# A change to a kernel

A Trainium2 kernel in Tile for eight cores. Each change is traced through the code before it is run; then its result is given, and at the end why.

## The inputs

From the reference program:

~~~python
kernel_name = 'mk_prb_d1_jaxref_r2_8f5806'
_drawn_inputs = setup_float32
def setup_float32(seed: int=0):
    np.random.seed(seed)
    _w = jnp.asarray
    def _L0_attn_setup():
        import jax, jax.numpy as jnp
        import numpy as np
        D_MODEL = 512
        N_HEADS = 64
        D_HEAD = D_MODEL // N_HEADS
        B = 2
        S = 1024
        def _xavier(key, fan):
            lim = np.sqrt(6.0 / (2 * fan)).astype(np.float32)
            return jax.random.uniform(key, (fan, fan), dtype=jnp.float32, minval=-lim, maxval=lim)
        key = jax.random.key(0)
        ks = jax.random.split(key, 9)
        blim = 1.0 / np.sqrt(D_MODEL)
        def bias(k):
            return jax.random.uniform(k, (D_MODEL,), dtype=jnp.float32, minval=-blim, maxval=blim)
        return {'x': jax.random.normal(ks[0], (B, S, D_MODEL), dtype=jnp.float32), 'Wq': _xavier(ks[1], D_MODEL), 'bq': bias(ks[2]), 'Wk': _xavier(ks[3], D_MODEL), 'bk': bias(ks[4]), 'Wv': _xavier(ks[5], D_MODEL), 'bv': bias(ks[6]), 'Wo': _xavier(ks[7], D_MODEL), 'bo': jnp.zeros((D_MODEL,), dtype=jnp.float32), 'beta': jnp.zeros((1,), dtype=jnp.float32)}
    _L0_attn_in = _L0_attn_setup()
    def _L0_ffn_setup():
        import jax, jax.numpy as jnp
        import numpy as np
        FP8_MAX = 448.0
        key = jax.random.key(0)
        k_x, k_w, k_b = jax.random.split(key, 3)
        B, S, IN, OUT = (4, 4096, 512, 512)
        x = jax.random.normal(k_x, (B, S, IN), dtype=jnp.float32)
        w_fp32 = jax.random.normal(k_w, (OUT, IN), dtype=jnp.float32)
        weight_fp8 = w_fp32.astype(jnp.float8_e4m3fn).astype(jnp.float32)
        bias = jax.random.normal(k_b, (OUT,), dtype=jnp.float32)
        input_scale = jnp.ones((1,), dtype=jnp.float32)
        weight_scale = jnp.ones((1,), dtype=jnp.float32)
        return {'x': x, 'weight_fp8': weight_fp8, 'bias': bias, 'input_scale': input_scale, 'weight_scale': weight_scale}
    _L0_ffn_in = _L0_ffn_setup()
    _d = {'L0_attn_x': _L0_attn_in['x'], 'L0_attn_Wq': _L0_attn_in['Wq'], 'L0_attn_bq': _L0_attn_in['bq'], 'L0_attn_Wk': _L0_attn_in['Wk'], 'L0_attn_bk': _L0_attn_in['bk'], 'L0_attn_Wv': _L0_attn_in['Wv'], 'L0_attn_bv': _L0_attn_in['bv'], 'L0_attn_Wo': _L0_attn_in['Wo'], 'L0_attn_bo': _L0_attn_in['bo'], 'L0_attn_beta': _L0_attn_in['beta'], 'L0_ffn_weight_fp8': _L0_ffn_in['weight_fp8'], 'L0_ffn_bias': _L0_ffn_in['bias'], 'L0_ffn_input_scale': _L0_ffn_in['input_scale'], 'L0_ffn_weight_scale': _L0_ffn_in['weight_scale']}
    _x0 = _d['L0_attn_x']
    _d['L0_attn_x'] = jax.random.normal(jax.random.fold_in(jax.random.key(0), 1), (4, 2048, 512), dtype=_x0.dtype)
    del _x0
    return _d
def setup_float32(seed=0):
    import zlib
    import numpy as np
    out = dict(_drawn_inputs(seed))
    spreads = {'L0_attn_bo': (0.0, 0.8)}
    factors = {'L0_attn_Wq': 8.0,
     'L0_attn_bq': 24.819,
     'L0_attn_Wk': 8.0,
     'L0_attn_bk': 27.858,
     'L0_attn_Wv': 8.0,
     'L0_attn_bv': 8.0,
     'L0_attn_Wo': 8.0}
    for name, (base, spread) in spreads.items():
        noise = np.random.default_rng([zlib.crc32(name.encode()), seed]).standard_normal(out[name].shape)
        drawn = base * np.exp(spread * noise) if base else spread * noise
        out[name] = jnp.asarray(drawn.astype(out[name].dtype))
    for name, factor in factors.items():
        out[name] = (out[name] * factor).astype(out[name].dtype)
    return out
def setup_inputs():
    return {k: jnp.asarray(v).astype(jnp.bfloat16) for k, v in setup_float32(0).items()}
~~~

## The kernel

This version passes the check below.

~~~python
import ml_dtypes
import numpy as np
import concourse.bass as bass
from concourse import mybir
from concourse.libnrt import (
    PhysicalAddress,
    get_dma_mask_from_physical,
    logical_to_physical_core_id,
)
BF = mybir.dt.bfloat16
F32 = mybir.dt.float32
OP = mybir.AluOpType
AF = mybir.ActivationFunctionType
ET = mybir.EngineType
AX = mybir.AxisListType
U16 = mybir.dt.uint16
def input_shard_spec():
    return {"L0_attn_x": (("core_a", "core_b"), "hbm", None)}
def _consts():
    p = np.arange(128)
    t = np.zeros((128, 820), np.float32)
    head = (p[:, None] // 8) % 4
    t[:, 0:4] = head == np.arange(4)[None]
    t[:, 4:148] = (p[:, None] // 8) == (np.arange(144) // 9)[None]
    t[:, 148:180] = np.arange(32)[None] >= (p[:, None] % 32)
    t[:, 180:308] = np.eye(128)
    t[:, 308:820] = -1.0 * ((p[:, None] % 64) == (np.arange(512) // 8)[None])
    return t.astype(ml_dtypes.bfloat16)
def _peer(arm, rank):
    core = arm.logical - arm.logical % 8 + rank
    phys = logical_to_physical_core_id(core, arm.node_id_4)
    pa = PhysicalAddress.from_phys(phys, node_id=arm.node_id_4)
    return pa, get_dma_mask_from_physical(arm.pa.phys, pa.phys)
def _mask_between(arm, src, dst):
    base = arm.logical - arm.logical % 8
    s = logical_to_physical_core_id(base + src, arm.node_id_4)
    d = logical_to_physical_core_id(base + dst, arm.node_id_4)
    return get_dma_mask_from_physical(s, d)
def kernel(tc, ins, outs):
    from contextlib import ExitStack
    nc = tc.nc
    x = ins["L0_attn_x"]
    W = {n: ins["L0_attn_W" + n] for n in "qkvo"}
    W["f"] = ins["L0_ffn_weight_fp8"]
    out = outs[0]
    NB = 8
    V, A, G, PE = nc.vector, nc.scalar, nc.gpsimd, nc.tensor
    def bc(ap, shape):
        return ap.broadcast_to(shape)
    es = ExitStack()
    with es:
        P1 = es.enter_context(tc.tile_pool(name="p1", bufs=1))
        Q2 = es.enter_context(tc.tile_pool(name="q2", bufs=2))
        PT = es.enter_context(tc.tile_pool(name="pt", bufs=1, space=bass.MemoryType.PSUM))
        PW = es.enter_context(tc.tile_pool(name="pw", bufs=1, space=bass.MemoryType.PSUM))
        PX = es.enter_context(tc.tile_pool(name="px", bufs=1, space=bass.MemoryType.PSUM))
        PS = es.enter_context(tc.tile_pool(name="ps", bufs=3, space=bass.MemoryType.PSUM))
        PO = es.enter_context(tc.tile_pool(name="po", bufs=1, space=bass.MemoryType.PSUM))
        K2 = es.enter_context(tc.tile_pool(name="k2", bufs=2))
        K3 = es.enter_context(tc.tile_pool(name="k3", bufs=3))
        ph1 = ExitStack()
        R1 = ph1.enter_context(tc.tile_pool(name="r1", bufs=1))
        R2 = ph1.enter_context(tc.tile_pool(name="r2", bufs=2))
        R3 = ph1.enter_context(tc.tile_pool(name="r3", bufs=3))
        es.enter_context(tc.manual_schedule())
        x_sb = P1.tile([128, NB, 512], BF, name="x_sb")
        xr = x.rearrange("o (b p) d -> p (o b) d", p=128)
        WT = {n: P1.tile([128, 4, 512], BF, name="wt_" + n) for n in "kqvfo"}
        def load_x(eng, b, n):
            eng.dma_start(x_sb[:, b : b + n, :], xr[:, b : b + n, :])
        def load_w(n):
            nc.sync.dma_start_transpose(WT[n][:], W[n][:, :])
        table = nc.inline_tensor(_consts(), name="ctab")
        cst = P1.tile([128, 820], BF, name="cst")
        def load_cst(eng, c0, c1):
            eng.dma_start(cst[:, c0:c1], table[:, c0:c1])
        load_x(nc.sync, 0, 1)
        load_w("k")
        load_x(A, 1, 1)
        load_cst(G, 180, 308)
        load_w("q")
        load_cst(nc.sync, 308, 820)
        load_cst(nc.sync, 0, 180)
        load_x(nc.sync, 4, 2)
        load_x(nc.sync, 6, 2)
        load_w("v")
        mask4 = P1.tile([128, 4], F32, name="mask4")
        smask = cst[:, 4:148]
        causal = cst[:, 148:180]
        ident = cst[:, 180:308]
        headneg = cst[:, 308:820]
        warm = P1.tile([128, 1], F32, name="warm")
        ones = P1.tile([1, 128], BF, name="ones")
        mhalf = P1.tile([128, 2], F32, name="mhalf")
        zero = P1.tile([128, 512], BF, name="zero")
        V.memset(warm[:], 0.0)
        V.memset(zero[:], 0.0)
        V.memset(ones[:], 1.0)
        V.memset(mhalf[:], -0.5)
        first = P1.tile([1, 128], BF, name="first")
        V.memset(first[:], 0.0)
        V.memset(first[:, 0:1], -1.0)
        A.activation(warm[:], warm[:], AF.Exp)
        load_x(A, 2, 2)
        idle = PW.tile([128, 512], F32, name="w")
        def spin(n, idle=idle):
            for _ in range(n):
                PE.matmul(idle[:], zero[:, 0:128], zero[:], start=True, stop=True)
        rows = R1.tile([1, 3, 512], BF, name="rows")
        for i, n in enumerate("kqv"):
            G.dma_start(rows[:, i, :], ins["L0_attn_b" + n][:].unsqueeze(0))
        scal = P1.tile([128, 4], BF, name="scal")
        for i, n in enumerate(("L0_attn_beta", "L0_ffn_input_scale", "L0_ffn_weight_scale")):
            G.dma_start(scal[:, i : i + 1], ins[n][:].unsqueeze(0).broadcast_to([128, 1]))
        be = P1.tile([128, 1], F32, name="be")
        sw = P1.tile([128, 1], F32, name="sw")
        rin = P1.tile([128, 1], F32, name="rin")
        rbc = R1.tile([128, 2, 512], BF, name="rbc")
        crow = P1.tile([128, 512], F32, name="crow")
        vbd = [P1.tile([128, 2, 4, 4, 144], BF, name=f"vbd{i}") for i in range(2)]
        carry = P1.tile([128, 4, 72], BF, name="carry")
        csend = P1.tile([128, 4, 72], BF, name="csend")
        out_sb = x_sb
        mv = P1.tile([128, NB, 2], F32, name="mv")
        st6 = P1.tile([128, NB, 6], F32, name="st6")
        pk = P1.tile([128, NB, 2], F32, name="pk")
        pky = P1.tile([128, NB, 2], F32, name="pky")
        vep = P1.tile([128, NB], F32, name="vep")
        MAG = float(1.5 * 2 ** 14)
        xnT, xqT, qT, kT, xns, xqs = {}, {}, {}, {}, {}, {}
        def stats(b):
            V.bn_stats(st6[:, b, :], x_sb[:, b, :])
            V.bn_aggr(mv[:, b, :], st6[:, b, :])
        def scales(b):
            bs = slice(b, b + 2)
            V.tensor_scalar(vep[:, bs], mv[:, bs, 1], 1e-5, None, OP.add)
            G.tensor_tensor(pk[:, bs, 0], vep[:, bs], mhalf[:], OP.pow)
        def offsets_g(b):
            bs = slice(b, b + 2)
            G.tensor_tensor(pk[:, bs, 1], mv[:, bs, 0], pk[:, bs, 0], OP.mult)
            G.tensor_scalar(pk[:, bs, 1], pk[:, bs, 1], -1.0, None, OP.mult)
        def center(b):
            A.activation(xns[b // 2][:, b % 2, :], x_sb[:, b, :], AF.Identity, bias=pk[:, b, 1:2], scale=pk[:, b, 0:1])
            G.memset(xns[b // 2][:, b % 2, 0:1], 1.0)
        def quick(b):
            xn = xns[b // 2][:, b % 2, :]
            V.tensor_scalar(xn, x_sb[:, b, :], mv[:, b, 0:1], pk[:, b, 0:1], OP.subtract, OP.mult)
            V.memset(xn[:, 0:1], 1.0)
        def new_xn(pr):
            xns[pr] = R2.tile([128, 2, 512], BF, name="xn")
            xnT[pr] = R3.tile([128, 2, 4, 128], BF, name="xnT")
        def flip_xn(pr):
            nc.sync.dma_start_transpose(xnT[pr][:].rearrange("p b k t -> p (b k) t"), xns[pr][:].rearrange("p b d -> p (b d)"))
        ys = {}
        def quant(b):
            if b % 2 == 0:
                ys[b // 2] = R2.tile([128, 2, 512], F32, name="y")
            A.activation(ys[b // 2][:, b % 2, :], x_sb[:, b, :], AF.Identity, bias=pky[:, b, 1:2], scale=pky[:, b, 0:1])
        def quant_steps():
            for pr in range(4):
                xqs[pr] = R2.tile([128, 2, 512], BF, name="xq")
                xq = xqs[pr][:].rearrange("p b d -> p (b d)")
                hi = ys[pr][:].rearrange("p b d -> p (b d)").bitcast(U16).rearrange("p (n two) -> p n two", two=2)[:, :, 1]
                V.tensor_scalar(xq.bitcast(U16), hi, 8.0, None, OP.add)
                yield
                V.tensor_scalar(xq.bitcast(U16), xq.bitcast(U16), 0xFFF0, None, OP.bitwise_and)
                yield
                V.tensor_scalar(xq, xq, MAG, MAG, OP.add, OP.subtract)
                yield
                V.tensor_scalar(xq, xq, 448.0, -448.0, OP.min, OP.max)
                flip_to(xqT, xqs, "xqT", pr, (0, 1))
                yield
        steps = quant_steps()
        def requant(n):
            for _ in range(n):
                next(steps)
        acc = PO.tile([128, 2, 512], F32, name="o")
        acx = PX.tile([128, 512], F32, name="x")
        wbs, fps = {}, {"k": acx[:], "q": acc[:, 1, :], "v": acc[:, 0, :]}
        def fold_row(n):
            PE.matmul(fps[n], ones[:], WT[n][0:1, 0, :], start=True, stop=True, skip_group_check=True)
            wbs[n] = R2.tile([128, 512], BF, name="wb")
            A.copy(wbs[n][:], fps[n])
        def fold_bias(i, n):
            PE.matmul(fps[n], first[:], rows[:, i, :], start=False, stop=True, skip_group_check=True)
        def fold_sub(n):
            for k in range(1, 4):
                V.tensor_tensor(WT[n][:, k, :], WT[n][:, k, :], wbs[n][:], OP.subtract)
            V.tensor_tensor(WT[n][:, 0, :], WT[n][:, 0, :], fps[n], OP.subtract)
        v_sb = P1.tile([128, NB, 4, 16, 9], BF, name="v_sb")
        sall = P1.tile([128, NB, 4, 2, 72], BF, name="sall")
        run = acc[:, 0, 0:288].rearrange("p (g e) -> p g e", e=72)
        loc = acc[:, 1, 0:288].rearrange("p (g e) -> p g e", e=72)
        late = []
        kx, qx, kps, qps, ms, mTs, zs = {}, {}, {}, {}, {}, {}, {}
        def proj(n, b):
            ps = PS.tile([128, 512], F32, name="s")
            for k in (1, 2, 3, 0):
                PE.matmul(ps[:], xnT[b // 2][:, b % 2, k, :], WT[n][:, k, :], start=(k == 1), stop=(k == 0), skip_group_check=True)
            return ps
        def peak_k(b):
            ms[b] = K3.tile([128, 128], BF, name="m")
            V.tensor_reduce(ms[b][:, 0:64], kps[b][:].rearrange("p (h d) -> p h d", d=8), AX.X, OP.max)
        def peak_q(b):
            V.tensor_reduce(ms[b][:, 64:128], qps[b][:].rearrange("p (h d) -> p h d", d=8), AX.X, OP.max)
        def turn(b):
            mps = PT.tile([128, 128], BF, name="t")
            PE.transpose(mps[:], ms[b][:], ident)
            mTs[b] = K3.tile([128, 128], BF, name="mT")
            A.copy(mTs[b][:], mps[:])
        kq, kqT = {}, {}
        def KX(b):
            return kq[b][:, 0, :] if b >= NB - 2 else kx[b // 2][:, b % 2, :]
        def QX(b):
            return kq[b][:, 1, :] if b >= NB - 2 else qx[b // 2][:, b % 2, :]
        def KT(b):
            return kqT[b][:, 0, :, :] if b >= NB - 2 else kT[b // 2][:, b % 2, :, :]
        def QT(b):
            return kqT[b][:, 1, :, :] if b >= NB - 2 else qT[b // 2][:, b % 2, :, :]
        def expo(b):
            pr, j = b // 2, b % 2
            if b >= NB - 2:
                kq[b] = P1.tile([128, 2, 512], BF, name=f"kq{b}")
            elif j == 0:
                kx[pr] = K3.tile([128, 2, 512], BF, name="kx")
                qx[pr] = K2.tile([128, 2, 512], BF, name="qx")
            PE.matmul(kps[b][:], mTs[b][0:64, :], headneg[0:64, :], start=False, stop=True, skip_group_check=True)
            PE.matmul(qps[b][:], mTs[b][64:128, :], headneg[64:128, :], start=False, stop=True, skip_group_check=True)
            A.activation(KX(b), kps[b][:], AF.Exp, scale=be[:])
        def expo_q(b):
            A.activation(QX(b), qps[b][:], AF.Exp, scale=be[:])
        def sums(b):
            k3 = KX(b).rearrange("p (h d) -> p h d", d=8)
            if b == NB - 1:
                zs[b] = K2.tile([128, 16, 4], F32, name="z1")
                V.tensor_reduce(zs[b][:].rearrange("p a h -> p (a h)"), k3, AX.X, OP.add)
                return
            z4 = K2.tile([128, 64, 4], F32, name="z4")
            z2 = K2.tile([128, 64, 2], F32, name="z2")
            zs[b] = K2.tile([128, 16, 4], F32, name="z1")
            G.tensor_tensor(z4[:], k3[:, :, 0:4], k3[:, :, 4:8], OP.add)
            G.tensor_tensor(z2[:], z4[:, :, 0:2], z4[:, :, 2:4], OP.add)
            G.tensor_tensor(zs[b][:].rearrange("p a h -> p (a h)"), z2[:, :, 0], z2[:, :, 1], OP.add)
        def invert(b):
            with nc.allow_low_precision(reason="one weight per key, in numerator and denominator alike"):
                V.reciprocal(v_sb[:, b, :, :, 8], zs[b][:].rearrange("p a h -> p h a"))
        vps = {}
        def project_v(b, ks):
            if ks[0] == 1:
                vps[b] = PW.tile([128, 64, 8], F32, name="w")
            for k in ks:
                PE.matmul(vps[b][:].rearrange("p (h a) d -> p h a d", h=4), xnT[b // 2][:, b % 2, k, :], WT["v"][:, k, :].rearrange("p (a h d) -> p h a d", h=4, d=8), start=(k == 1), stop=(k == 0))
        def values(b):
            vv = v_sb[:, b, :, :, :].rearrange("p h a e -> p (h a) e")
            V.tensor_tensor(vv[:, :, 0:8], vps[b][:], bc(vv[:, :, 8:9], [128, 64, 8]), OP.mult)
        def states(b, js):
            for j in js:
                n = 64 * j + 64
                for g in range(4):
                    for u in range(2):
                        a = 4 * g + 2 * u
                        rr = slice(64 * u, 64 * u + 64)
                        dst = (run if j else late[0] if b == NB - 1 else loc)[rr, g, :]
                        st = g == 0 and (b == 0 or j == 0)
                        PE.matmul(dst.rearrange("p (i h e) -> p i h e", i=2, h=4), KX(b)[0:n, 32 * a : 32 * a + 64], v_sb[0:n, b, :, a : a + 2, :].rearrange("p h i e -> p i h e"), start=st, stop=True, skip_group_check=True)
        def keep_run(b):
            A.copy(sall[:, b + 1, :, 1, :] if b < NB - 1 else csend[:], run)
        def keep(b):
            A.copy(sall[:, b, :, 0, :], late[0] if b == NB - 1 else loc)
        def flip_to(d, s, nm, pr, js):
            if 0 in js:
                d[pr] = P1.tile([128, 2, 4, 128], BF, name=f"{nm}{pr}")
            sl = slice(js[0], js[-1] + 1)
            nc.sync.dma_start_transpose(d[pr][:, sl, :, :].rearrange("p b k t -> p (b k) t"), s[pr][:, sl, :].rearrange("p b d -> p (b d)"))
        def flip(b):
            pr, j = b // 2, b % 2
            if b >= NB - 2:
                kqT[b] = P1.tile([128, 2, 4, 128], BF, name=f"kqT{b}")
                nc.sync.dma_start_transpose(kqT[b][:].rearrange("p b k t -> p (b k) t"), kq[b][:].rearrange("p b d -> p (b d)"))
                return
            if j == 0:
                return
            js = (0, 1)
            flip_to(kT, kx, "kT", pr, js)
            flip_to(qT, qx, "qT", pr, js)
        PD = es.enter_context(tc.tile_pool(name="pd", bufs=1, space=bass.MemoryType.DRAM))
        vd = [PD.tile([256, 576], BF, name=f"vd{i}") for i in range(4)]
        def drain(pr):
            nc.sync.dma_start(vd[pr][:].rearrange("(b p) f -> p b f", p=128), v_sb[:, 2 * pr : 2 * pr + 2, :, :, :].rearrange("p b h a e -> p b (h a e)"))
        def fill(pr):
            t = vbd[pr % 2]
            for h in range(4):
                nc.sync.dma_start(
                    t[32 * h : 32 * h + 32, :, :, h, :].rearrange("p b j f -> p (b j) f"),
                    vd[pr][:].rearrange("(q s) (h f) -> h s q f", s=32, f=144)[h],
                )
        pts, kbds = {}, {}
        def widen(b, hs, eng=V):
            pr, pj = b // 2, b % 2
            if b not in kbds:
                kbds[b] = Q2.tile([128, 16, 4, 32], BF, name="kbd")
            for h in hs:
                src = KT(b).rearrange("p g (j s) -> p (g j) s", s=32)
                if eng is A:
                    A.activation(kbds[b][:, :, h, :], src, AF.Copy, scale=mask4[:, h : h + 1])
                else:
                    eng.tensor_scalar(kbds[b][:, :, h, :], src, mask4[:, h : h + 1], None, OP.mult)
        tops = {}
        def extend(eng, b):
            eng.tensor_tensor(sall[:, b, :, 1, :], sall[:, b, :, 1, :], carry[:], OP.add)
            eng.tensor_tensor(sall[:, b, :, 0, :], sall[:, b, :, 0, :], sall[:, b, :, 1, :], OP.add)
        def tidy(b):
            tops[b] = Q2.tile([128, 8, 2, 72], BF, name="top")
            f = sall[:, b, :, :, :].rearrange("p g j e -> p (g j) e")
            V.tensor_tensor(tops[b][:], bc(f.unsqueeze(2), [128, 8, 2, 72]), bc(smask.rearrange("p (u e) -> p u e", u=2).unsqueeze(1), [128, 8, 2, 72]), OP.mult)
        def scores(b, half, spare=False):
            pr, pj = b // 2, b % 2
            if half == 0:
                pts[b] = [Q2.tile([128, 4, 192], BF, name=f"pt{i}") for i in range(4)]
            sc = [PS.tile([128, 2, 192], F32, name="s") if i < 3 else PX.tile([128, 2, 192], F32, name="x") for i in range(4) if not (spare and i == 2)]
            if spare:
                sc.insert(2, PT.tile([128, 2, 192], F32, name="t"))
            for g in range(2 * half, 2 * half + 2):
                for j in range(4):
                    c0 = 96 * (j // 2) + 64 * (j % 2)
                    nq = 64 - 32 * (j % 2)
                    for i in range(4):
                        rr = slice(32 * i, 32 * i + 32)
                        PE.matmul(sc[i][:, g % 2, c0 : c0 + nq], kbds[b][rr, 4 * g + j, :, :].rearrange("p h s -> p (h s)"), QT(b)[rr, g, 32 * j : 32 * j + nq], start=True, stop=True)
            return sc
        def pour(b, sc, i, half, eng=A):
            dst = pts[b][i][:, 2 * half : 2 * half + 2, :]
            if eng is A:
                A.copy(dst, sc[i][:])
            else:
                eng.tensor_copy(dst, sc[i][:])
        def gate(b, i, g0, g1, eng):
            d = pts[b][i][:, g0:g1, :].rearrange("p g (r c s) -> p (g r) c s", r=2, c=3)[:, :, 0:3:2, :]
            m = bc(causal.unsqueeze(1).unsqueeze(1), [128, 2 * (g1 - g0), 2, 32])
            eng.tensor_tensor(d, d, m, OP.mult)
        def local(b, ob, first):
            pr, pj = b // 2, b % 2
            for w in range(2):
                for i in range(4):
                    for g in range(4):
                        a = 4 * g + i
                        for r in range(2):
                            j = 2 * r + w
                            c0, nq = 96 * r + 64 * w, 64 - 32 * w
                            PE.matmul(ob[32 * j : 32 * j + nq, g // 2, 144 * (g % 2) + 36 * i : 144 * (g % 2) + 36 * i + 36].rearrange("p (h e) -> p h e", e=9), pts[b][i][:, g, c0 : c0 + nq], vbd[pr % 2][:, pj, j, :, 9 * a : 9 * a + 9], start=(first and g % 2 == 0 and i == 0 and w == 0), stop=True, skip_group_check=True)
        def past(b, ob, first):
            pr, pj = b // 2, b % 2
            top = tops[b][:].rearrange("p (g j) u e -> p g j (u e)", g=4)
            for g in range(4):
                for h in range(2):
                    cs = slice(64 * h, 64 * h + 64)
                    PE.matmul(ob[cs, g // 2, 144 * (g % 2) : 144 * (g % 2) + 144], QT(b)[:, g, cs], top[:, g, 1 - h, :], start=(first and g % 2 == 0), stop=True, skip_group_check=True, tile_position=(0, 64 * h))
        def normalize(b, ob):
            o_sb = Q2.tile([128, 4, 128], BF, name="o_sb")
            rd = Q2.tile([128, 2, 32], F32, name="rd")
            of = ob[:, :, 0:288].rearrange("p u (q e) -> p u q e", e=9)
            V.reciprocal(rd[:], of[:, :, :, 8])
            for u in range(2):
                V.tensor_tensor(
                    o_sb[:, 2 * u : 2 * u + 2, :].rearrange("p g (q d) -> p (g q) d", d=8),
                    of[:, u, :, 0:8],
                    bc(rd[:, u, :].unsqueeze(2), [128, 32, 8]), OP.mult)
            return o_sb
        def ffn(b):
            if b < NB - 2:
                fo = [(PW.tile([128, 512], F32, name="w"), 0, 512)]
            else:
                fo = [(PW.tile([128, 256], F32, name="w"), 0, 256), (PS.tile([128, 256], F32, name="s"), 256, 512)]
            for f, c0, c1 in fo:
                ffn_part(b, f, c0, c1)
            return fo
        def ffn_part(b, f, c0, c1):
            for k in range(4):
                PE.matmul(f[:], xqT[b // 2][:, b % 2, k, :], WT["f"][:, k, c0:c1], start=(k == 0), stop=False, skip_group_check=True)
            if b >= NB - 2:
                PE.matmul(f[:], ident, xc[:, b, c0:c1], start=False, stop=False, skip_group_check=True)
        def turn_o(b, o_sb):
            tps = PT.tile([128, 4, 128], BF, name="t")
            for g in range(4):
                PE.transpose(tps[:, g, :], o_sb[:, g, :], ident)
            oT = Q2.tile([128, 4, 128], BF, name="oT")
            for u in range(2):
                A.copy(oT[:, 2 * u : 2 * u + 2, :], tps[:, 2 * u : 2 * u + 2, :])
            return oT
        def finish(b, fo, oT):
            for f, c0, c1 in fo:
                for k in range(4):
                    PE.matmul(f[:], oT[:, k, :], WT["o"][:, k, c0:c1], start=False, stop=(k == 3), skip_group_check=True)
            for f, c0, c1 in fo:
                if b < NB - 2:
                    V.tensor_tensor(out_sb[:, b, c0:c1], f[:], xc[:, b, c0:c1], OP.add)
                elif b == NB - 1 and c0:
                    V.tensor_copy(out_sb[:, b, c0:c1], f[:])
                else:
                    A.copy(out_sb[:, b, c0:c1], f[:])
        spin(10)
        stats(0)
        stats(1)
        scales(0)
        G.memset(vbd[0][:].bitcast(F32), 0.0)
        new_xn(0)
        fold_row("k")
        for b in range(2):
            quick(b)
            tp = PS.tile([128, 4, 128], BF, name="s")
            for k in range(4):
                PE.transpose(tp[:, k, :], xns[0][:, b, 128 * k : 128 * k + 128], ident)
            A.copy(xnT[0][:, b, :, :], tp[:])
        fold_bias(0, "k")
        spin(2)
        fold_sub("k")
        stats(2)
        G.memset(vbd[1][:].bitcast(F32), 0.0)
        A.activation(be[:], scal[:, 0:1], AF.Exp)
        slots = {3: (0, 2, 1), 4: (1, 2, 1), 5: (1, 2, 1), 6: (1, 2, 1), 7: (1, 0, 0)}
        for t in range(NB):
            if t != 1:
                kps[t] = proj("k", t)
                peak_k(t)
            requant(slots.get(t, (0, 0, 0))[0])
            if t == 0:
                fold_row("q")
                spin(2)
                fold_bias(1, "q")
                spin(2)
                fold_sub("q")
                stats(3)
                scales(2)
            qps[t] = proj("q", t)
            peak_q(t)
            if t == 0:
                kps[1] = proj("k", 1)
                new_xn(1)
                for b in (2, 3):
                    quick(b)
                flip_xn(1)
                peak_k(1)
            if t in (1, 2):
                c = 2 * t + 2
                stats(c)
                stats(c + 1)
                scales(c)
                offsets_g(c)
                G.tensor_scalar(pky[:, c : c + 2, :], pk[:, c : c + 2, :], rin[:], None, OP.mult)
            if t:
                invert(t - 1)
            requant(slots.get(t, (0, 0, 0))[1])
            if t == 0:
                fold_row("v")
            if t >= 2:
                states(t - 2, (1, 0))
            if t == 7:
                keep_run(5)
            first_ks = {0: (), 1: (1, 2, 3, 0)}.get(t, (1,))
            if t:
                project_v(t - 1, first_ks)
            turn(t)
            if 1 <= t < 3:
                quant(t - 1)
            if 3 <= t < 7:
                A.activation(WT["f"][:, t - 3, :], WT["f"][:, t - 3, :], AF.Copy, scale=sw[:])
            if t > 1:
                project_v(t - 1, (2, 3, 0))
            elif t:
                spin(1, PS.tile([128, 512], F32, name="s"))
            else:
                spin(2)
                fold_bias(2, "v")
            expo(t)
            if t == 0:
                spin(3)
            expo_q(t)
            if 2 <= t < 7:
                keep_run(t - 2)
            if t >= 2:
                keep(t - 2)
            if t == 7:
                widen(0, range(4))
            if t:
                values(t - 1)
            sums(t)
            requant(slots.get(t, (0, 0, 0))[2])
            if t == 0:
                fold_sub("v")
                V.reciprocal(rin[:], scal[:, 1:2])
                offsets_g(0)
                G.tensor_scalar(pky[:, 0:2, :], pk[:, 0:2, :], rin[:], None, OP.mult)
                offsets_g(2)
                G.tensor_scalar(pky[:, 2:4, :], pk[:, 2:4, :], rin[:], None, OP.mult)
                G.tensor_tensor(sw[:], scal[:, 1:2], scal[:, 2:3], OP.mult)
                G.tensor_copy(mask4[:], cst[:, 0:4])
                G.memset(carry[:], 0.0)
                G.memset(sall[:, 0, :, 1, :], 0.0)
            if t in (1, 2):
                c = 2 * t + 2
            if 1 <= t < 3:
                new_xn(t + 1)
                center(2 * t + 2)
                center(2 * t + 3)
                flip_xn(t + 1)
            if t == 0:
                load_w("f")
                load_w("o")
            if t == 2:
                for i, n in enumerate(("L0_attn_bo", "L0_ffn_bias")):
                    G.dma_start(rbc[:, i, :], ins[n][:].unsqueeze(0).broadcast_to([128, 512]))
            if t == 3:
                G.tensor_tensor(crow[:], rbc[:, 0, :], rbc[:, 1, :], OP.add)
            for b in {3: (2, 3), 4: (4, 5), 5: (6, 7)}.get(t, ()):
                quant(b)
            for b in {4: (0, 1), 5: (2, 3), 6: (4, 5), 7: (6, 7)}.get(t, ()):
                G.tensor_tensor(x_sb[:, b, :], x_sb[:, b, :], crow[:], OP.add)
            flip(t)
            if t in (2, 4, 6):
                drain(t // 2 - 1)
            if t == 4:
                fill(0)
            if t == 5:
                fill(1)
        sc = scores(0, 0, True)
        invert(7)
        project_v(7, (1, 2, 3, 0))
        for i in range(4):
            pour(0, sc, i, 0, A if i else V)
        for i in range(2):
            gate(0, i, 0, 2, G)
        states(6, (1, 0))
        keep_run(6)
        sc = scores(0, 1)
        values(7)
        drain(3)
        keep(6)
        late.append(PT.tile([128, 4, 72], F32, name="t")[:])
        states(7, (1, 0))
        for i in range(2, 4):
            gate(0, i, 0, 2, V)
        for i in range(2):
            pour(0, sc, i, 1, V)
        pour(0, sc, 2, 1)
        keep_run(7)
        pour(0, sc, 3, 1)
        for i in range(4):
            gate(0, i, 2, 4, V)
        fo = ffn(0)
        widen(1, (0, 1))
        widen(1, (2, 3), A)
        keep(7)
        xc = x_sb
        ph1.close()
        PR = es.enter_context(tc.tile_pool(name="pr", bufs=1, reuse_waits="tile"))
        recv = PR.tile([128, NB - 2, 7, 512], BF, name="recv")
        tail = [PR.tile([128, 7, 256], BF, name=f"tail{i}") for i in range(4)]
        outf = out.rearrange("n (h b p) d -> p (n h) b d", p=128, b=NB)
        def ship(b, cols, groups, sem):
            nc.sync.dma_start(outf[:, 0, b, :], out_sb[:, b, :])
            for arm in tc.SwitchCoreId([ET.Pool, ET.SP], n=128):
                r = arm.logical % 8
                for i, (c0, c1) in enumerate(cols):
                    land = recv[:, b] if b < NB - 2 else tail[2 * (b - NB + 2) + i][:]
                    at = [sem + i * len(groups) + k for k in range(len(groups))]
                    if r:
                        pa, m = _peer(arm, 0)
                        k = [r in range(*g) for g in groups].index(True)
                        own = {"local_sem": cc.sems[13]} if b == NB - 1 else {}
                        cc.remote_dma(land[:, r - 1, :], out_sb[:, b, c0:c1], remote_sem=cc.sems[at[k]], pid=pa.pnc, routing_id=pa.rid, dma_engine_mask=m, **own)
                        if own and i == len(cols) - 1:
                            cc.wait_inc(cc.sems[13], len(cols) * bin(m).count("1"), block_collective=True)
                        continue
                    for k, (g0, g1) in enumerate(groups):
                        n = sum(bin(_mask_between(arm, s, 0)).count("1") for s in range(g0, g1))
                        cc.wait_inc(cc.sems[at[k]], n, acquire=[land[:, g0 - 1 : g1 - 1, :]])
                        nc.sync.dma_start(outf[:, g0:g1, b, c0:c1], land[:, g0 - 1 : g1 - 1, :])
        cc = es.enter_context(tc.collective(replica_groups=[list(range(8))], shared_outs=[carry[:], recv[:]] + [t[:] for t in tail], sems=14))
        for arm in tc.SwitchCoreId([ET.Pool], n=128):
            r = arm.logical % 8
            if r % 2 == 0:
                pa, m = _peer(arm, r + 1)
                cc.remote_dma(carry[:], csend[:], remote_sem=cc.sems[0], pid=pa.pnc, routing_id=pa.rid, dma_engine_mask=m)
            else:
                cc.wait_inc(cc.sems[0], bin(_mask_between(arm, r - 1, r)).count("1"), acquire=[carry[:]])
        extend(G, 1)
        ob = PO.tile([128, 2, 512], F32, name="o")
        local(0, ob, True)
        sc = scores(1, 0)
        widen(2, range(4))
        for i in range(4):
            pour(1, sc, i, 0, V if i == 1 else A)
        for i in range(2):
            gate(1, i, 0, 2, G)
        spin(4, PT.tile([128, 512], F32, name="t"))
        extend(V, 0)
        tidy(0)
        sc = scores(1, 1)
        for i in range(4):
            pour(1, sc, i, 1)
        past(0, ob, False)
        sc = scores(2, 0)
        spin(2, PT.tile([128, 512], F32, name="t"))
        for i in range(2):
            gate(1, i, 2, 4, G)
        for i in range(2):
            pour(2, sc, i, 0)
        extend(G, 2)
        for i in range(2):
            gate(2, i, 0, 2, G)
        tidy(1)
        o_sb = normalize(0, ob)
        for b in range(1, NB - 1):
            oT = turn_o(b - 1, o_sb)
            gate(b, 2, 0, 4, V)
            gate(b, 3, 0, 4, V)
            tidy(b + 1)
            if b + 2 < NB:
                widen(b + 2, (0, 1))
                extend(G, b + 2)
            ob = PO.tile([128, 2, 512], F32, name="o")
            past(b, ob, True)
            if b > 1:
                sc = scores(b + 1, 0)
                for i in range(4):
                    pour(b + 1, sc, i, 0)
                for i in range(2):
                    gate(b + 1, i, 0, 2, G)
            else:
                for i in range(2, 4):
                    pour(2, sc, i, 0)
            finish(b - 1, fo, oT)
            local(b, ob, False)
            if b in (1, 3):
                fill(2 + b // 2)
            ship(b - 1, ((0, 512),), ((1, 8),), b)
            sc = scores(b + 1, 1)
            for i in range(4):
                pour(b + 1, sc, i, 1)
            for i in range(2):
                gate(b + 1, i, 2, 4, G)
            o_sb = normalize(b, ob)
            if b + 2 < NB:
                widen(b + 2, (2, 3))
            fo = ffn(b)
        b = NB - 1
        halves = ((0, 256), (256, 512))
        oT = turn_o(b - 1, o_sb)
        gate(b, 2, 0, 4, V)
        gate(b, 3, 0, 4, V)
        ob = PO.tile([128, 2, 512], F32, name="o")
        past(b, ob, True)
        finish(b - 1, fo[:1], oT)
        local(b, ob, False)
        o_sb = normalize(b, ob)
        finish(b - 1, fo[1:], oT)
        ship(b - 1, halves, ((1, 8),), b)
        fo = [(PW.tile([128, 256], F32, name="w"), 0, 256), (PS.tile([128, 256], F32, name="s"), 256, 512)]
        ffn_part(b, *fo[0])
        oT = Q2.tile([128, 4, 128], BF, name="oT")
        tps = [PT.tile([128, 2, 128], BF, name="t"), PX.tile([128, 2, 128], BF, name="x")]
        for u in range(2):
            for g in range(2):
                PE.transpose(tps[u][:, g, :], o_sb[:, 2 * u + g, :], ident)
        A.copy(oT[:, 0:2, :], tps[0][:])
        V.tensor_copy(oT[:, 2:4, :], tps[1][:])
        ffn_part(b, *fo[1])
        finish(b, fo, oT)
        ship(b, halves, ((1, 4), (4, 8)), b + 2)
~~~

## The check

Each version is built for the chip and then run in the instruction-level simulator with its race detector on. The run must end, and the outputs must be finite and agree with the reference within bounds. A version can fail by a data race, a semaphore race, a deadlock, NaN or inf, wrong values, a read of memory that it has not written, or a refusal by the build. The simulator fills memory that was never written with NaN and refuses most reads of bytes that still belong to an earlier tile. Tile gives a tile its slot at its first write; tiles of one tag take their slots in the order in which the code first writes them, while other ready work may be reordered; a deadlock over slots is found when the kernel is built. The race detector takes semaphore waits and drains, with what follows from them, as order. Queue order serves between TensorE's matmuls and transposes, except in the row-tile case below; on another engine it does not order a compute instruction's write after an earlier compute instruction's read, whatever the distance. It also counts as data races, when nothing orders them, two engines on one PSUM bank and 32-partition quadrant, reads included; two matmuls from different row tiles of one tiling mode into one bank and quadrant; and two Pool instructions in which different Q7 cores both read or both write the same 16 partitions, the cores being counted from each operand's start partition. A wait on an engine's compute instruction covers its earlier compute instructions. Most reads of SBUF or PSUM bytes last written under another tensor's name are refused, padding included.

## Change 1, to the kernel above

~~~diff
--- before.py
+++ after.py
@@ -598,16 +598,15 @@
         sc = scores(1, 1)
         for i in range(4):
             pour(1, sc, i, 1)
+        spin(1, PT.tile([128, 512], F32, name="t"))
         past(0, ob, False)
+        spin(3, PT.tile([128, 512], F32, name="t"))
         sc = scores(2, 0)
-        spin(2, PT.tile([128, 512], F32, name="t"))
         for i in range(2):
             gate(1, i, 2, 4, G)
-        for i in range(2):
-            pour(2, sc, i, 0)
+        pour(2, sc, 0, 0)
         extend(G, 2)
-        for i in range(2):
-            gate(2, i, 0, 2, G)
+        gate(2, 0, 0, 2, G)
         tidy(1)
         o_sb = normalize(0, ob)
         for b in range(1, NB - 1):
@@ -627,8 +626,9 @@
                 for i in range(2):
                     gate(b + 1, i, 0, 2, G)
             else:
-                for i in range(2, 4):
+                for i in range(1, 4):
                     pour(2, sc, i, 0)
+                gate(2, 1, 0, 2, G)
             finish(b - 1, fo, oT)
             local(b, ob, False)
             if b in (1, 3):
~~~

### Trace

1. Hunks, in the diff's order.
   - Hunk 1a adds `spin(1, PT.tile([128, 512], F32, name="t"))` between the pours of `scores(1, 1)` and `past(0, ob, False)`. It touches PSUM tag "t" (one slot) and reads `zero`.
   - Hunk 1b puts a `spin(3, ...)` on a new "t" tile before `scores(2, 0)` and removes the `spin(2, ...)` that stood after it.
   - Hunk 1c pours only `sc[0]` of `scores(2, 0)` before `extend(G, 2)`, where `sc[0]` and `sc[1]` were poured.
   - Hunk 1d gates only `pts[2][0]`, columns 0:2, before `tidy(1)`.
   - Hunk 2 makes the `else` branch at b = 1 run `range(1, 4)` and then `gate(2, 1, 0, 2, G)`.

2. Are the new spins legal and in space? `spin` issues `PE.matmul(idle[:], zero[:, 0:128], zero[:], start=True, stop=True)`. The moving operand is 128×512 bf16 and the output 512 fp32, which is 2 KiB, one bank. The Trainium skill's PSUM page limits one matmul output to one bank, and this fits exactly. Tag "t" already held [128,512] F32 tiles, so the pool does not grow. `zero` is written by `V.memset(zero[:], 0.0)` at the start, under that name, and nothing later writes it.

3. Can slot "t" block? Its writers in order are `late[0]`, the spin(4) tile, the spin(1) tile, the spin(3) tile, then `tps` in `turn_o(0)`. `late[0]` is last read by `keep(7)`, issued on ScalarE well before. The spin tiles have no reader, so each is finished with its last matmul. No cycle is possible: every release depends only on earlier TensorE work. The tiles are never read, so no read meets bytes of another tile.

4. Do the spins disturb PE neighbours? On one side are the row-tiled matmuls of `scores(1, 1)`, which write "s" and "x" banks; on the other are `past(0)` into `ob` and `scores(2, 0)`. All are different banks from "t". A `first_mm` clears only its own bank, so the sums in `ob` (from `local(0, ob, True)`) keep their bits, and `past(0, ob, False)` still adds. The closest other writer of "t" after them is the transposes in `turn_o`, full-array as well.

5. Does `sc` still name the tiles of `scores(2, 0)` when poured later? After `sc = scores(2, 0)` the next assignment reached at b = 1 is `sc = scores(b + 1, 1)`, after the `else` branch; the `if b > 1` arm is not taken. So `pour(2, sc, 1, 0)`, `(2, ..)` and `(3, ..)` all read half 0. With the early `pour(2, sc, 0, 0)`, i = 0..3 are each poured exactly once.

6. Is `sc[1]`'s PSUM slot taken meanwhile? Tag "s" has three slots, holding `sc[0..2]`; "x" holds `sc[3]`. Between `scores(2, 0)` and the late pours stand `normalize(0)`, `turn_o(0)` on "t", V gates, `tidy(2)`, `widen(3, ..)`, `extend(G, 3)` and `past(1)` on "o". None asks for "s". `finish(0)` uses `fo` in "w". The next request is `scores(2, 1)`, after all four pours, so three slots come free in time.

7. What about `pt1` in SBUF? `pts[2][1]` is the third tile of tag `pt1` with two slots, so it takes the slot of `pts[0][1]`, whose readers are in `local(0, ob, True)`, issued earlier. Its first write moves to b = 1, still before `pts[3][1]` at b = 2. Order in the tag holds.

8. Is the gate moved with its data? `gate(2, 1, 0, 2, G)` reads and writes columns 0:2 of `pts[2][1]`, just written by `pour(2, sc, 1, 0)`. The later `pour(2, sc, 1, 1)` and gate with columns 2:4 follow, and `gate(2, 2, 0, 4, V)` at b = 2 is on another tile. The consumer, `local(2, ...)`, comes at b = 2. Each half is gated once: nothing is missed or masked twice. All operands start at partition 0, so the Q7 cores keep their own partitions, and GpSimd touches SBUF only.

9. Can the queue order now deadlock? ScalarE runs pour(2,0), the two `oT` copies, then pours 1..3. The copies need `turn_o(0)`, which needs `normalize(0)` on VectorE, which needs `past(0)`. None of those needs pour(2,1). Pool runs gate(2,0), `extend(G, 3)`, gate(2,1), then the arm of `ship(0)`; gate(2,1) needs only pour(2,1). `local(1)` needs gates on `pts[1]`, which precede on Pool. Remote sends and semaphore counts in `ship` are unaltered. No loop closes.

10. Weighing: only warm-up matmuls and one pour and gate pair move, and all remain between producer and consumer. The riskiest new access is the late read of `sc[1]` by ScalarE, closed by `scores(2, 1)` being the next request for "s", after `for i in range(1, 4)`. The forecast is a pass.

Verdict before the run: it passes the check (chance of passing: 95 in 100).

### Result

The version passed the check.

## Why change 1 passed

A near version read memory that it had not written, or went out of bounds:

~~~text
concourse.bass_interp.WorkerFailure: Worker process crashed during simulation: 1 (exit code 1), 2 (exit code 1), 3 (exit code 1), 4 (exit code 1), 5 (exit code 1), 6 (exit code 1), 7 (exit code 1), 8 (exit code 1)
Worker 1 raised RuntimeError: Attempt to read data for sbuf tensor pt1_1264 (id: 132) accessed memory that's potentially conflicting with
- pt1_793 (line 319, id: 116)
(The other workers' errors are in this exception's `raised`, and on stderr.)
~~~

From that version to this one:

~~~diff
--- before.py
+++ after.py
@@ -607,6 +607,5 @@
         pour(2, sc, 0, 0)
         extend(G, 2)
-        for i in range(2):
-            gate(2, i, 0, 2, G)
+        gate(2, 0, 0, 2, G)
         tidy(1)
         o_sb = normalize(0, ob)
@@ -630,4 +629,5 @@
                 for i in range(1, 4):
                     pour(2, sc, i, 0)
+                gate(2, 1, 0, 2, G)
             finish(b - 1, fo, oT)
             local(b, ob, False)
~~~

The easiest break was the order of pour and gate on `pts[2][1]`. The change delays `pour(2, sc, 1, 0)` to the `else` branch at b = 1, and `gate` works in place: `eng.tensor_tensor(d, d, m, OP.mult)` reads what the pour writes. The line that keeps it right is `gate(2, 1, 0, 2, G)`, placed after the loop `for i in range(1, 4)`; before `tidy(1)` only `gate(2, 0, 0, 2, G)` remains, behind `pour(2, sc, 0, 0)`.

The near version kept `for i in range(2)` around the early gate. Its gate for i = 1 therefore came before any pour of that tile. `pts[2][1]` is the third tile of tag `pt1` in `Q2`, which has `bufs=2`, so its slot had held `pts[0][1]`. The message reports a read through `pt1_1264` of bytes conflicting with `pt1_793`; these are likely `pts[2][1]` and `pts[0][1]`. The rule comes from the checker: most reads of bytes that still belong to an earlier tile are refused, this gate's among them. Semaphores cannot repair this, since the code itself asks for the read before the write. On a chip that gate would mask stale bytes, but the later pour of the same columns would overwrite them and they would stay ungated, giving wrong scores (not run).

The added spins write only "t" tiles that nothing reads.

The trace in hindsight. Step 8 decided it: the late gate reads what `pour(2, sc, 1, 0)` has just written; step 7 named the slot rightly. Two side statements are false. Step 3 says "every release depends only on earlier TensorE work", but the slot of `late[0]` is released by the ScalarE copy in `keep(7)`, which the same step names. Step 9 says of the gates on `pts[1]` that they "precede on Pool", but tiles 2 and 3 are gated on VectorE by `gate(b, 2, 0, 4, V)` and `gate(b, 3, 0, 4, V)`. Neither alters the finding. Step 10 ranked the late read of `sc[1]` riskiest; the near version failed instead at the gate. The pass settles the doubts about slots and deadlock for the simulator.

To carry over. When a write that fills a tile is delayed, check that every in-place operation on that tile moves behind it, above all where the tile reuses a slot of its tag.
